# A change to a kernel

A Trainium2 kernel in Tile for eight cores. Each change is traced through the code before it is run; then its result is given, and at the end why.

## The inputs

From the reference program:

~~~python
kernel_name = 'mk_macaron_d1_jaxref_r8_d34b66'
~~~

The reference program's inputs, by name, type and shape, before any split over the cores:

~~~text
L0_attn_hidden_states: bfloat16 [1, 2048, 512]
L0_attn_Wq: bfloat16 [4096, 512]
L0_attn_Wk: bfloat16 [1024, 512]
L0_attn_Wv: bfloat16 [1024, 512]
L0_attn_Wo: bfloat16 [512, 4096]
L0_attn_Wg: bfloat16 [4096, 512]
L0_attn_Win: bfloat16 [32, 512]
L0_attn_dt_bias: bfloat16 [32]
L0_attn_A_log_bias: bfloat16 [32]
L0_attn_gnorm_w: bfloat16 [128]
L0_ffn_router_weight: bfloat16 [64, 512]
L0_ffn_router_bias: bfloat16 [64]
L0_ffn_expert_bias: bfloat16 [64, 512]
~~~

## The kernel

This version passes the check below.

~~~python
import numpy as np
import ml_dtypes
import concourse.bass as bass
import concourse.tile as tile
from concourse import mybir
BF = mybir.dt.bfloat16
F32 = mybir.dt.float32
ACT = mybir.ActivationFunctionType
ALU = mybir.AluOpType
PSUM = bass.MemoryType.PSUM
DRAM = bass.MemoryType.DRAM
GROUPS = [list(range(8))]
CORES = ("core_a", "core_b", "hbm")
P = 128
HID = 512
L = 2048
NCH = 16
NH = 4
def input_shard_spec():
    return {
        "L0_attn_Wq": (CORES, None),
        "L0_attn_Wk": (CORES, None),
        "L0_attn_Wv": (CORES, None),
        "L0_attn_Wg": (CORES, None),
        "L0_attn_Win": (CORES, None),
        "L0_attn_dt_bias": (CORES,),
        "L0_attn_A_log_bias": (CORES,),
        "L0_attn_Wo": (None, CORES),
    }
def _tables():
    inv = 1.0 / 10000.0 ** (np.arange(0, P, 2, dtype=np.float32) / P)
    ang = np.arange(L, dtype=np.float32)[None, :] * inv.astype(np.float32)[:, None]
    cos = np.concatenate([np.cos(ang), np.cos(ang)], 0)
    sin = np.concatenate([-np.sin(ang), np.sin(ang)], 0)
    idx = np.arange(P)
    b16 = lambda a: np.ascontiguousarray(a.astype(ml_dtypes.bfloat16))
    sel = np.zeros((P, 8, P), np.float32)
    for n in range(8):
        for s in range(8):
            for t in range(16):
                sel[s * 16 + t, n, n * 16 + t] = 1.0
    return dict(
        cs=b16(np.stack([cos, sin], 1)),
        ident=b16(np.eye(P)),
        ident32=np.eye(P, dtype=np.float32),
        ones=b16(np.full((P, P), 1.0 / P)),
        sel=b16(sel),
        tri=(idx[:, None] <= idx[None, :]).astype(np.float32),
        one32=np.ones((P, P), np.float32),
        mask=np.where(idx[None, :] >= idx[:, None], 0.0, -1e30).astype(np.float32),
    )
def kernel(tc: tile.TileContext, ins: dict, outs: list) -> None:
    from contextlib import ExitStack
    nc = tc.nc
    out = outs[0]
    x_d = ins["L0_attn_hidden_states"]
    with ExitStack() as es:
        const = es.enter_context(tc.tile_pool(name="const", bufs=1))
        big = es.enter_context(tc.tile_pool(name="big", bufs=1))
        work = es.enter_context(tc.tile_pool(name="work", bufs=2))
        small = es.enter_context(tc.tile_pool(name="small", bufs=4))
        psum = es.enter_context(tc.tile_pool(name="psum", bufs=1, space=PSUM))
        dram = es.enter_context(tc.tile_pool(name="dram", bufs=1, space=DRAM))
        def pst(tag, bufs, shape=(P, 512), dt=F32):
            return psum.tile(list(shape), dt, name="ps_" + tag, tag=tag, bufs=bufs)
        ET = mybir.EngineType
        es.enter_context(
            tc.manual_schedule(engines={ET.Activation, ET.PE, ET.DVE, ET.Pool})
        )
        nc.scalar.preload_act_table_set("natural_log_exp_and_others")
        pid = nc.sync.partition_id()
        xv = x_d.rearrange("o (a n r t) h -> (o r) a n t h", a=2, n=8, r=8, t=16)
        xb = []
        for a in range(2):
            t = big.tile([P, HID], BF, name=f"xb{a}")
            nc.sync.dma_start(
                out=t[:],
                in_=xv[bass.ds(pid, 1), a].rearrange("o n t h -> (o n) t h"),
            )
            xb.append(t)
        tab = _tables()
        def load_const(name, dt, q):
            arr = tab[name]
            d = nc.inline_tensor(arr, name=f"c_{name}")
            t = const.tile(list(arr.shape), dt, name=name)
            q.dma_start(out=t[:], in_=d[:])
            return t
        def load_in(name, shape, src, q=nc.sync):
            t = const.tile(shape, BF, name=name)
            q.dma_start(out=t[:], in_=src)
            return t
        def load_w(key, rows):
            nt = rows // P
            tag = {"Wq": "ktok", "Wg": "vtok", "Wo": "gate"}.get(key, "raw_" + key)
            t = big.tile([P, nt, HID], BF, name="raw_" + key, tag=tag, bufs=4 if tag == "gate" else 1)
            nc.sync.dma_start(
                out=t[:], in_=ins["L0_attn_" + key].rearrange("(a p) h -> p a h", p=P)
            )
            return t
        ident = load_const("ident", BF, nc.gpsimd)
        rw = load_in("rw", [64, HID], ins["L0_ffn_router_weight"][:, :])
        rb = load_in("rb", [1, 64], ins["L0_ffn_router_bias"][:].unsqueeze(0))
        eb = load_in("eb", [64, HID], ins["L0_ffn_expert_bias"][:, :])
        wv = load_w("Wv", 128)
        win = load_in("raw_Win", [NH, HID], ins["L0_attn_Win"][:, :])
        wk = load_w("Wk", 128)
        wq = load_w("Wq", 512)
        wg = load_w("Wg", 512)
        gw = load_in("gw", [P, 1], ins["L0_attn_gnorm_w"][:].unsqueeze(1))
        alog = load_in("alog", [P, NH], ins["L0_attn_A_log_bias"][:].partition_broadcast(P))
        dtb = load_in("dtb", [P, NH], ins["L0_attn_dt_bias"][:].partition_broadcast(P))
        wo = load_w("Wo", 512)
        tri = load_const("tri", F32, nc.gpsimd)
        one32 = load_const("one32", F32, nc.gpsimd)
        ident32 = load_const("ident32", F32, nc.gpsimd)
        ones = load_const("ones", BF, nc.gpsimd)
        mask = load_const("mask", F32, nc.gpsimd)
        cs_t = load_const("cs", BF, nc.sync)
        sel = load_const("sel", BF, nc.sync)
        onesrow = const.tile([1, P], BF, name="onesrow")
        nc.vector.memset(onesrow[:], 1.0)
        eps = const.tile([P, 1], F32, name="eps")
        nc.vector.memset(eps[:], 1e-5)
        sl = lambda i: slice(i * P, (i + 1) * P)
        rot = [0]
        def alt(shape=(P, 512), dt=F32):
            tags = [("y", 2), ("s", 1), ("c", 1), ("ss", 1), ("y", 2), ("o", 1)]
            t = tags[rot[0] % 6]
            rot[0] += 1
            return pst(t[0], t[1], shape, dt)
        rwT = const.tile([P, 4, 64], BF, name="rwT")
        pt = alt((P, 4, 64), BF)
        for kt in range(4):
            nc.tensor.transpose(pt[:, kt, :], rw[:, sl(kt)], ident[:64, :64])
        nc.scalar.copy(rwT[:], pt[:])
        def ln_stats(src, nm, n=P):
            st = small.tile([P, 6], F32, name="st", tag="st")
            nc.vector.bn_stats(st[:n], src)
            mv = small.tile([P, 2], F32, name="mv", tag="mv")
            nc.vector.bn_aggr(mv[:n], st[:n])
            rs = small.tile([P, 1], F32, name="rs", tag="rs")
            nc.scalar.activation(rs[:n], mv[:n, 1:2], ACT.Ln, bias=eps[:n])
            nc.scalar.activation(rs[:n], rs[:n], ACT.Exp, scale=-0.5)
            return mv, rs
        def normed_T(src, mv, rs, dst, n=P):
            h = work.tile([P, HID], BF, name="h", tag="h")
            nc.vector.tensor_scalar(
                h[:n], src, mv[:n, 0:1], rs[:n], op0=ALU.subtract, op1=ALU.mult
            )
            p = pst("proj", 2, (P, 4, P), BF)
            for kt in range(4):
                nc.tensor.transpose(p[:, kt, :n], h[:n, sl(kt)], ident[:n, :n])
            nc.vector.tensor_copy(dst, p[:, :, :n])
        def ffn_steps(src, dst, n=P):
            mv, rs = ln_stats(src, "f", n)
            yield
            hT = work.tile([P, 4, P], BF, name="hT", tag="hT")
            normed_T(src, mv, rs, hT[:, :, :n], n)
            yield
            pl = pst("proj", 2, (P, 64))
            for kt in range(4):
                nc.tensor.matmul(
                    pl[:n], hT[:, kt, :n], rwT[:, kt, :], start=kt == 0, stop=False
                )
            nc.tensor.matmul(pl[:n], onesrow[:, :n], rb[:], start=False, stop=True)
            m8 = small.tile([P, 8], F32, name="m8", tag="m8")
            nc.vector.max(m8[:n], pl[:n])
            nm = small.tile([P, 1], F32, name="nm", tag="nm")
            nc.vector.tensor_scalar(nm[:n], m8[:n, 0:1], -1.0, None, op0=ALU.mult)
            ex = small.tile([P, 64], F32, name="ex", tag="ex", bufs=2)
            z = small.tile([P, 1], F32, name="z", tag="z")
            nc.scalar.activation(ex[:n], pl[:n], ACT.Exp, bias=nm[:n], accum_out=z[:n])
            yield
            w = small.tile([P, 64], BF, name="w", tag="w")
            ws = small.tile([P, 1], F32, name="ws", tag="ws")
            nc.vector.scalar_tensor_tensor(
                w[:n], pl[:n], m8[:n, 7:8], ex[:n], op0=ALU.is_ge, op1=ALU.mult,
                accum_out=ws[:n],
            )
            s2 = small.tile([P, 1], F32, name="s2", tag="s2")
            nc.vector.tensor_scalar(z[:n], z[:n], 2.0, None, op0=ALU.mult)
            nc.vector.reciprocal(s2[:n], z[:n])
            pw = pst("proj", 2, (64, P), BF)
            nc.tensor.transpose(pw[:, :n], w[:n], ident[:n, :n])
            wT = small.tile([64, P], BF, name="wT", tag="wT")
            nc.vector.tensor_copy(wT[:, :n], pw[:, :n])
            u = small.tile([P, 1], F32, name="u", tag="u")
            nc.vector.scalar_tensor_tensor(
                u[:n], ws[:n], s2[:n], rs[:n], op0=ALU.mult, op1=ALU.mult
            )
            c = small.tile([P, 1], F32, name="c", tag="c")
            nc.vector.tensor_scalar(
                c[:n], mv[:n, 0:1], u[:n], -1.0, op0=ALU.mult, op1=ALU.mult
            )
            nc.vector.tensor_scalar(u[:n], u[:n], 1.0, None, op0=ALU.add)
            t = work.tile([P, HID], F32, name="t", tag="fft", bufs=1)
            nc.vector.tensor_scalar(t[:n], src, u[:n], c[:n], op0=ALU.mult, op1=ALU.add)
            yield
            pm = pst("proj", 2)
            nc.tensor.matmul(pm[:n], wT[:, :n], eb[:], start=True, stop=True)
            nc.vector.scalar_tensor_tensor(
                dst, pm[:n], s2[:n], t[:n], op0=ALU.mult, op1=ALU.add
            )
        def exchange(cc, k, dst, src, pattern, repeat):
            kw = dict(repeat=pattern) if repeat else dict(rearrange=pattern)
            inc = cc.remote_dma_broadcast_einops(dst, src, remote_sem=cc.sems[k], **kw)
            cc.wait_inc(cc.sems[k], inc, acquire=[dst])
        evs = [big.tile([P, 8, 4, P], BF, name=f"ev{a}", tag=f"ev{a}") for a in range(2)]
        every = [big.tile([P, 4, 8, P], BF, name=f"hc{a}", tag=f"hc{a}") for a in range(2)]
        x1 = [big.tile([P, HID], F32, name=f"x1_{a}") for a in range(2)]
        x1c = big.tile([32, HID], F32, name="x1c")
        cc1 = es.enter_context(ExitStack())
        ccg = cc1.enter_context(
            tc.collective(replica_groups=GROUPS, shared_outs=[e[:] for e in evs], sems=2)
        )
        def pre(a):
            t = x1[a]
            yield from ffn_steps(xb[a][:], t[:])
            mv, rs = ln_stats(t[:], "n")
            yield
            hn = work.tile([P, 4, P], BF, name="hn", tag="hn")
            normed_T(t[:], mv, rs, hn[:])
            exchange(ccg, a, evs[a][:], hn[:], "R p k f -> S p R k f", True)
            yield
        def wT4(dst, srcs, scale=None):
            p = alt((P, 4, P), BF)
            for i, s in enumerate(srcs):
                nc.tensor.transpose(p[:, i, :], s, ident[:])
            if scale is None:
                nc.scalar.copy(dst, p[:])
            else:
                nc.scalar.activation(dst, p[:], ACT.Copy, scale=scale)
        wvT = const.tile([P, 4, 132], BF, name="wvT")
        wkT = const.tile([P, 4, P], BF, name="wkT")
        wgT = const.tile([P, NH, 4, P], BF, name="wgT")
        wqT = const.tile([P, NH, 4, P], BF, name="wqT")
        woT = const.tile([P, NH, HID], BF, name="woT")
        gw32 = const.tile([P, 1], F32, name="gw32")
        nA = const.tile([P, NH], F32, name="nA")
        def w_v():
            wT4(wvT[:, :, 0:P], [wv[:, 0, sl(k)] for k in range(4)])
            pw_ = alt((P, 4, NH), BF)
            for kt in range(4):
                nc.tensor.transpose(pw_[:, kt, :], win[:, sl(kt)], ident[:NH, :NH])
            nc.scalar.copy(wvT[:, :, P : P + NH], pw_[:])
        def w_k():
            wT4(wkT[:], [wk[:, 0, sl(k)] for k in range(4)])
        def w_g(h):
            wT4(wgT[:, h], [wg[:, h, sl(k)] for k in range(4)])
        def w_q(h):
            wT4(wqT[:, h], [wq[:, h, sl(k)] for k in range(4)])
        def w_o(h):
            wT4(
                woT[:, h, :].rearrange("p (a b) -> p a b", a=4),
                [wo[:, k, sl(h)] for k in range(4)],
                gw32[:],
            )
        A = pre(0)
        next(A)
        next(A)
        next(A)
        w_v()
        w_k()
        w_q(0)
        next(A)
        w_q(1)
        w_q(2)
        next(A)
        B = pre(1)
        w_q(3)
        w_g(0)
        next(A)
        next(B)
        w_g(1)
        w_g(2)
        next(B)
        w_g(3)
        nc.vector.tensor_copy(gw32[:], gw[:])
        nc.scalar.activation(nA[:], alog[:], ACT.Exp)
        nc.vector.tensor_scalar(nA[:], nA[:], -1.0, None, op0=ALU.mult)
        next(B)
        next(B)
        next(B)
        def hcopy(a):
            for kt in range(4):
                nc.vector.tensor_copy(
                    every[a][:, kt].rearrange("p n (r t) -> p n r t", r=8),
                    evs[a][:, :, kt, :].rearrange("p r (n t) -> p n r t", n=8),
                )
        recv = [big.tile([P, 8, HID], BF, name=f"recv{a}") for a in range(2)]
        gate, qT, qe, vw, dec = {}, {}, {}, {}, {}
        ktok = big.tile([P, NCH, P], BF, name="ktok", tag="ktok")
        vtok = big.tile([P, NCH, P], BF, name="vtok", tag="vtok")
        bcol = big.tile([P, NCH, NH], F32, name="bcol")
        cdec = big.tile([P, NCH, NH], F32, name="cdec")
        wcol = big.tile([P, NCH, NH], F32, name="wcol")
        def grp(g, kt):
            n0 = (g % 2) * 64
            return evs[g // 2][:, :, kt, n0 : n0 + 64].rearrange(
                "p r (n t) -> p n r t", n=4
            )
        def v_dt(half):
            ev = every[half]
            zt = small.tile([P, 8, NH], F32, name="zt", tag="zt", bufs=2)
            for n2 in range(4):
                p = alt((P, 2, 256))
                for j in range(2):
                    n = n2 * 2 + j
                    for kt in range(4):
                        nc.tensor.matmul(
                            p[:, j, 0:132],
                            ev[:, kt, n, :],
                            wvT[:, kt, :],
                            start=kt == 0,
                            stop=kt == 3,
                        )
                c0 = half * 8 + n2 * 2
                nc.scalar.copy(vtok[:, c0 : c0 + 2, :], p[:, :, 0:P])
                nc.vector.tensor_tensor(
                    zt[:, n2 * 2 : n2 * 2 + 2, :],
                    p[:, :, P : P + NH],
                    dtb[:].unsqueeze(1).broadcast_to([P, 2, NH]),
                    op=ALU.add,
                )
            s32 = lambda nm: small.tile([P, 8, NH], F32, name=nm, tag=nm, bufs=2)
            yield
            na = s32("na")
            nc.vector.scalar_tensor_tensor(
                na[:], zt[:], -1.0, zt[:], op0=ALU.mult, op1=ALU.min
            )
            nc.scalar.activation(na[:], na[:], ACT.Exp)
            nc.scalar.activation(na[:], na[:], ACT.Ln, bias=1.0)
            dt = s32("dt")
            nc.vector.scalar_tensor_tensor(
                dt[:], zt[:], 0.0, na[:], op0=ALU.max, op1=ALU.add
            )
            g = s32("g")
            nc.vector.tensor_tensor(
                g[:], dt[:], nA[:].unsqueeze(1).broadcast_to([P, 8, NH]), op=ALU.mult
            )
            nc.vector.tensor_scalar(dt[:], dt[:], 1e-18, None, op0=ALU.max)
            yield
            pg = alt((P, 2, 32))
            gf = g[:].rearrange("p a b -> p (a b)")
            nc.tensor.matmul(pg[:, 0, :], tri[:], gf, start=True, stop=True)
            nc.tensor.matmul(pg[:, 1, :], one32[:], gf, start=True, stop=True)
            hs = slice(half * 8, half * 8 + 8)
            nc.scalar.activation(dt[:], dt[:], ACT.Ln)
            nc.scalar.activation(
                cdec[:, hs, :].rearrange("p a b -> p (a b)"), pg[:, 1, :], ACT.Exp
            )
            Gc = s32("Gc")
            Gf = Gc[:].rearrange("p a b -> p (a b)")
            nc.vector.tensor_copy(Gf, pg[:, 0, :])
            nc.vector.tensor_tensor(bcol[:, hs, :], dt[:], Gc[:], op=ALU.subtract)
            wl = s32("wl")
            nc.vector.tensor_tensor(
                wl[:].rearrange("p a b -> p (a b)"), pg[:, 1, :],
                bcol[:, hs, :].rearrange("p a b -> p (a b)"), op=ALU.add
            )
            nc.scalar.activation(wcol[:, hs, :], wl[:], ACT.Exp)
            yield
            pr = alt((32, P))
            nc.tensor.transpose(pr[:], Gf, ident32[:])
            grow = small.tile([32, P], F32, name="grow", tag="grow", bufs=1)
            nc.vector.tensor_copy(grow[:], pr[:])
            erow = small.tile([32, P], BF, name="erow", tag="erow", bufs=1)
            nc.scalar.activation(erow[:], pr[:], ACT.Exp)
            gd = dram.tile([32, P], F32, name=f"gd{half}")
            ed = dram.tile([32, P], BF, name=f"ed{half}")
            nc.sync.dma_start(out=gd[:], in_=grow[:])
            nc.sync.dma_start(out=ed[:], in_=erow[:])
            gb[half] = (gd, ed)
        def fetch(pair, which, store):
            if pair >= NCH // 2:
                return
            src = gb[pair // 4][which]
            rs = slice((pair % 4) * 8, (pair % 4) * 8 + 8)
            t = work.tile(
                [P, 8 * P], (F32, BF)[which], name=("Gb", "eGb")[which], tag=("Gb", "eGb")[which]
            )
            nc.sync.dma_start(
                out=t[:], in_=src[rs, :].rearrange("a b -> (a b)").partition_broadcast(P)
            )
            store[pair] = t[:].rearrange("p (n h i) -> p n h i", n=2, h=NH)
        def gate_mm(g, h):
            if g not in gate:
                gate[g] = big.tile([P, NH, 512], BF, name="gate", tag="gate", bufs=4)
            p = alt()
            for kt in range(4):
                nc.tensor.matmul(
                    p[:], wgT[:, h, kt, :], grp(g, kt), start=kt == 0, stop=kt == 3
                )
            return g, h, p
        def gate_act(g, h, p):
            nc.scalar.activation(gate[g][:, h, :], p[:], ACT.Silu)
        def gate_unit(g, h):
            gate_act(*gate_mm(g, h))
        def qk_unit(g, h, early=False):
            if g not in qT:
                qT[g] = big.tile([P, NH + 1, 512], BF, name="qT", tag="qT", bufs=3)
            raw = work.tile([P, 512], BF, name="raw", tag="raw", bufs=4)
            sw = work.tile([P, 512], BF, name="sw", tag="sw", bufs=4)
            p = alt() if early else pst("proj", 2)
            for kt in range(4):
                w = wkT[:, kt, :] if h == 4 else wqT[:, h, kt, :]
                nc.tensor.matmul(p[:], w, grp(g, kt), start=kt == 0, stop=kt == 3)
            nc.scalar.copy(raw[:], p[:])
            nc.sync.dma_start(out=sw[0:64], in_=raw[64:128])
            nc.sync.dma_start(out=sw[64:128], in_=raw[0:64])
            return g, h, raw, sw
        def rope(unit):
            g, h, raw, sw = unit
            gs = slice(g * 512, (g + 1) * 512)
            nc.vector.tensor_tensor(raw[:], raw[:], cs_t[:, 0, gs], op=ALU.mult)
            nc.vector.tensor_tensor(sw[:], sw[:], cs_t[:, 1, gs], op=ALU.mult)
            nc.vector.tensor_tensor(qT[g][:, h, :], raw[:], sw[:], op=ALU.add)
        def k_transpose(g):
            p = pst("proj", 2, (P, 4, P), BF)
            for j in range(4):
                nc.tensor.transpose(p[:, j, :], qT[g][:, NH, sl(j)], ident[:])
            nc.vector.tensor_copy(ktok[:, g * 4 : g * 4 + 4, :], p[:])
        Gbs, eGbs, gms = {}, {}, {}
        gb = [None, None]
        def p_gm(c):
            if c >= NCH:
                return
            gm = work.tile([P, NH, P], F32, name="gm", tag="gm")
            nc.gpsimd.tensor_tensor(
                gm[:],
                Gbs[c // 2][:, c % 2],
                mask[:].unsqueeze(1).broadcast_to([P, NH, P]),
                op=ALU.add,
            )
            gms[c] = gm
            if c % 2 == 1:
                fetch(c // 2 + 2, 0, Gbs)
        def a_dec(c):
            if c >= NCH:
                return
            gm = gms.pop(c)
            dec[c] = big.tile([P, NH, P], BF, name="dec", tag="dec", bufs=5)
            for h in range(NH):
                nc.scalar.activation(
                    dec[c][:, h, :], gm[:, h, :], ACT.Exp, bias=bcol[:, c, h : h + 1]
                )
        def p_vw(c):
            if c >= NCH - 1:
                return
            vw[c] = big.tile([P, NH, P], BF, name="vw", tag="vw", bufs=9)
            nc.gpsimd.tensor_tensor(
                vw[c][:],
                vtok[:, c, :].unsqueeze(1).broadcast_to([P, NH, P]),
                wcol[:, c, :].unsqueeze(2).broadcast_to([P, NH, P]),
                op=ALU.mult,
            )
        def p_qe(c):
            if c >= NCH:
                return
            if c > 0:
                qe[c] = big.tile([P, NH, P], BF, name="qe", tag="qe", bufs=3)
                nc.gpsimd.tensor_tensor(
                    qe[c][:],
                    qT[c // 4][:, 0:NH, sl(c % 4)],
                    eGbs[c // 2][:, c % 2],
                    op=ALU.mult,
                )
            if c % 2 == 1:
                fetch(c // 2 + 2, 1, eGbs)
        state = {}
        def t_scores(c):
            if c >= NCH:
                return
            cs = sl(c % 4)
            qt = qT[c // 4]
            ps = pst("s", 1, (P, NH, P))
            nc.tensor.matmul(ps[:], qt[:, NH, cs], qt[:, 0:NH, cs], start=True, stop=True)
            state["s", c] = ps
        def v_sd(c):
            if c >= NCH:
                return
            sd = work.tile([P, NH, P], BF, name="sd", tag="sd")
            nc.vector.tensor_tensor(sd[:], state.pop(("s", c))[:], dec[c][:], op=ALU.mult)
            state["sd", c] = sd
        def t_y(c):
            py = pst("y", 2, (P, NH, P))
            nc.tensor.matmul(
                py[:], vtok[:, c, :], state.pop(("sd", c))[:], start=True, stop=c == 0
            )
            if c > 0:
                sb = state["S"]
                for h in range(NH):
                    nc.tensor.matmul(
                        py[:, h, :], sb[:, h, :], qe[c][:, h, :], start=False, stop=h == NH - 1
                    )
            state["py", c] = py
        def t_cs(c):
            if c >= NCH - 1:
                return
            pc = pst("c", 1, (P, NH, P))
            nc.tensor.matmul(pc[:], ktok[:, c, :], vw[c][:], start=True, stop=True)
            state["pc"] = pc
        def p_S(c):
            if c >= NCH - 1 or c == 0:
                return
            tmp = work.tile([P, NH, P], F32, name="tmp", tag="tmp", bufs=1)
            nc.gpsimd.tensor_tensor(
                tmp[:],
                state["S"][:],
                cdec[:, c, :].unsqueeze(2).broadcast_to([P, NH, P]),
                op=ALU.mult,
            )
            state["tmp"] = tmp
        def v_S(c):
            if c >= NCH - 1:
                return
            pc = state.pop("pc")
            sb = work.tile([P, NH, P], BF, name="sb", tag="sb")
            if c == 0:
                nc.vector.tensor_copy(sb[:], pc[:])
            else:
                nc.vector.tensor_tensor(sb[:], pc[:], state.pop("tmp")[:], op=ALU.add)
            state["S"] = sb
        def a_sq(c):
            sq = work.tile([P, NH, P], BF, name="sq", tag="sq")
            nc.scalar.activation(sq[:], state["py", c][:], ACT.Square)
            state["sq", c] = sq
        def v_yg(c):
            yg = work.tile([P, NH, P], BF, name="yg", tag="yg")
            nc.vector.tensor_tensor(
                yg[:], state.pop(("py", c))[:], gate[c // 4][:, :, sl(c % 4)], op=ALU.mult
            )
            state["yg", c] = yg
        def t_ss(c):
            pss = pst("ss", 1, (P, NH, P))
            nc.tensor.matmul(
                pss[:], ones[:], state.pop(("sq", c))[:], start=True, stop=True
            )
            state["ss", c] = pss
        def a_rr(c):
            lt = work.tile([P, NH, P], F32, name="lt", tag="lt", bufs=1)
            nc.scalar.activation(lt[:], state.pop(("ss", c))[:], ACT.Ln, bias=eps[:])
            rr = work.tile([P, NH, P], BF, name="rr", tag="rr")
            nc.scalar.activation(rr[:], lt[:], ACT.Exp, scale=-0.5)
            state["rr", c] = rr
        def v_yn(c):
            if c < 0:
                return
            yg = state["yg", c]
            nc.vector.tensor_tensor(yg[:], yg[:], state.pop(("rr", c))[:], op=ALU.mult)
        def t_o(c):
            if c < 0:
                return
            yg = state.pop(("yg", c))
            po = pst("o", 1)
            for h in range(NH):
                nc.tensor.matmul(
                    po[:], yg[:, h, :], woT[:, h, :], start=h == 0, stop=h == NH - 1
                )
            state["po", c] = po
        def a_ob(c):
            if c < 0:
                return
            if c % 2 == 0:
                state["o"] = work.tile([P, 2, HID], BF, name="ob", tag="ob")
            nc.scalar.copy(state["o"][:, c % 2, :], state.pop(("po", c))[:])
        def send(c, lone=False):
            if c < 0 or (c % 2 == 0 and not lone):
                return
            n = c % 8
            lo = n if lone else n - 1
            exchange(
                cc,
                c - 7 if lone else c // 2,
                recv[c // 8][:, lo : n + 1, :],
                state["o"][:, lo % 2 : n % 2 + 1, :],
                "R (S t) c f -> S (R t) c f",
                False,
            )
        ov = out.rearrange("o (a n r t) h -> (o a) n t r h", a=2, n=8, r=8, t=16)
        def finish_steps(a, n0, n1, res, k):
            np_ = (n1 - n0) * 16
            pa = pst("proj", 2)
            for n in range(n0, n1):
                nc.tensor.matmul(
                    pa[:np_],
                    sel[:, n - n0, :np_],
                    recv[a][:, n, :],
                    start=n == n0,
                    stop=n == n1 - 1,
                )
            x2 = work.tile([P, HID], F32, name="x2", tag="x2", bufs=2)
            nc.vector.tensor_tensor(x2[:np_], pa[:np_], res, op=ALU.add)
            yield
            ob = work.tile([P, HID], BF, name="fo", tag="fo", bufs=2)
            yield from ffn_steps(x2[:np_], ob[:np_], np_)
            dst = fin[a][n0 * 16 : n1 * 16]
            exchange(cc, 9 + k, dst, ob[:np_], "R p f -> S p R f", True)
            for n in range(n0, n1):
                nc.sync.dma_start(out=ov[a, n], in_=fin[a][n * 16 : (n + 1) * 16])
            yield
        pend = []
        def step_unit(g, h):
            u = qk_unit(g, h, True)
            if len(pend) > 1:
                rope(pend.pop(0))
            pend.append(u)
        hcopy(0)
        step_unit(0, 4)
        va = v_dt(0)
        next(va)
        list(B)
        step_unit(0, 0)
        next(va)
        step_unit(0, 1)
        next(va)
        step_unit(0, 2)
        list(va)
        fetch(0, 0, Gbs)
        p_gm(0)
        p_gm(1)
        step_unit(0, 3)
        fetch(0, 1, eGbs)
        cc1.close()
        nc.sync.dma_start(out=x1c[:], in_=x1[1][96:128])
        step_unit(1, 4)
        fetch(1, 0, Gbs)
        a_dec(0)
        step_unit(1, 0)
        a_dec(1)
        step_unit(1, 1)
        p_gm(2)
        for c in range(8):
            p_vw(c)
        step_unit(1, 2)
        fetch(1, 1, eGbs)
        a_dec(2)
        hcopy(1)
        step_unit(1, 3)
        vb = v_dt(1)
        next(vb)
        next(vb)
        gates = [(g, h) for g in range(4) for h in range(NH)]
        ng = lambda: gate_unit(*gates.pop(0))
        gq = []
        for _ in range(1):
            gq.append(gate_mm(*gates.pop(0)))
        next(vb)
        gq.append(gate_mm(*gates.pop(0)))
        list(vb)
        gq.append(gate_mm(*gates.pop(0)))
        for u in gq:
            gate_act(*u)
        fin = [
            big.tile([P, 8, HID], BF, name=f"fin{a}", tag=f"hc{a}") for a in range(2)
        ]
        cc = es.enter_context(
            tc.collective(
                replica_groups=GROUPS,
                shared_outs=[t[:] for t in recv + fin],
                sems=12,
            )
        )
        p_gm(3)
        p_qe(0)
        p_qe(1)
        while pend:
            rope(pend.pop(0))
        for _ in range(3):
            ng()
        k_transpose(0)
        for h in range(NH):
            w_o(h)
            ng()
        t_scores(0)
        v_sd(0)
        for _ in range(3):
            ng()
        k_transpose(1)
        while gates:
            ng()
        units = [(g, h) for g in (2, 3) for h in (4, 0, 1, 2, 3)]
        nc.scalar.preload_act_table_set("natural_log_exp_and_others")
        pend = []
        fa = None
        done_k = []
        for c in range(NCH):
            t_y(c)
            t_scores(c + 1)
            t_cs(c)
            v_yn(c - 1)
            t_o(c - 1)
            p_S(c)
            a_sq(c)
            a_dec(c + 3)
            v_sd(c + 1)
            v_S(c)
            t_ss(c)
            a_ob(c - 1)
            send(c - 1)
            a_rr(c)
            v_yg(c)
            for u in pend:
                rope(u)
                if u[1] == 4:
                    done_k.append(u[0])
            pend = []
            if c < 10:
                pend.append(qk_unit(*units.pop(0)))
            if done_k and c % 4 == 2:
                k_transpose(done_k.pop(0))
            p_qe(c + 2)
            p_vw(c + 8)
            p_gm(c + 4)
            if c == 10:
                fa = finish_steps(0, 0, 8, x1[0][:], 0)
            if c >= 10:
                next(fa, None)
        list(fa)
        fb = finish_steps(1, 0, 6, x1[1][0:96], 1)
        fc = finish_steps(1, 6, 8, x1c[:], 2)
        c = NCH
        send(c - 2, True)
        v_yn(c - 1)
        next(fb)
        t_o(c - 1)
        a_ob(c - 1)
        send(c - 1, True)
        next(fb)
        next(fb)
        next(fb)
        next(fc)
        next(fb)
        next(fc)
        next(fb)
        list(fc)
        list(fb)
~~~

## The check

Each version is built for the chip and then run in the instruction-level simulator with its race detector on. The run must end, and the outputs must be finite and agree with the reference within bounds. A version can fail by a data race, a semaphore race, a deadlock, NaN or inf, wrong values, a read of memory that it has not written, or a refusal by the build. The simulator fills memory that was never written with NaN and refuses most reads of bytes that still belong to an earlier tile. Tile gives a tile its slot at its first write; tiles of one tag take their slots in the order in which the code first writes them, while other ready work may be reordered; a deadlock over slots is found when the kernel is built.

## Change 1, to the kernel above

~~~diff
--- before.py
+++ after.py
@@ -104,8 +104,8 @@
         wv = load_w("Wv", 128)
         win = load_in("raw_Win", [NH, HID], ins["L0_attn_Win"][:, :])
         wk = load_w("Wk", 128)
+        wg = load_w("Wg", 512)
         wq = load_w("Wq", 512)
-        wg = load_w("Wg", 512)
         gw = load_in("gw", [P, 1], ins["L0_attn_gnorm_w"][:].unsqueeze(1))
         alog = load_in("alog", [P, NH], ins["L0_attn_A_log_bias"][:].partition_broadcast(P))
         dtb = load_in("dtb", [P, NH], ins["L0_attn_dt_bias"][:].partition_broadcast(P))
@@ -150,7 +150,7 @@
             p = pst("proj", 2, (P, 4, P), BF)
             for kt in range(4):
                 nc.tensor.transpose(p[:, kt, :n], h[:n, sl(kt)], ident[:n, :n])
-            nc.vector.tensor_copy(dst, p[:, :, :n])
+            (nc.scalar.copy if n == P else nc.vector.tensor_copy)(dst, p[:, :, :n])
         def ffn_steps(src, dst, n=P):
             mv, rs = ln_stats(src, "f", n)
             yield
@@ -193,7 +193,7 @@
                 c[:n], mv[:n, 0:1], u[:n], -1.0, op0=ALU.mult, op1=ALU.mult
             )
             nc.vector.tensor_scalar(u[:n], u[:n], 1.0, None, op0=ALU.add)
-            t = work.tile([P, HID], F32, name="t", tag="fft", bufs=1)
+            t = work.tile([P, HID], F32, name="t", tag="fft", bufs=2)
             nc.vector.tensor_scalar(t[:n], src, u[:n], c[:n], op0=ALU.mult, op1=ALU.add)
             yield
             pm = pst("proj", 2)
@@ -255,32 +255,29 @@
                 [wo[:, k, sl(h)] for k in range(4)],
                 gw32[:],
             )
-        A = pre(0)
-        next(A)
-        next(A)
-        next(A)
-        w_v()
-        w_k()
-        w_q(0)
-        next(A)
-        w_q(1)
-        w_q(2)
-        next(A)
-        B = pre(1)
-        w_q(3)
-        w_g(0)
-        next(A)
-        next(B)
-        w_g(1)
-        w_g(2)
-        next(B)
-        w_g(3)
+        A, B = pre(0), pre(1)
+        for fill in (
+            [],
+            [w_v, w_k],
+            [lambda: w_g(0), lambda: w_g(1)],
+            [lambda: w_g(2), lambda: w_g(3)],
+            [lambda: w_q(0), lambda: w_q(1)],
+        ):
+            next(A)
+            next(B)
+            for f in fill:
+                f()
+        list(A)
+        list(B)
+        nc.sync.dma_start(out=x1c[:], in_=x1[1][96:128])
         nc.vector.tensor_copy(gw32[:], gw[:])
         nc.scalar.activation(nA[:], alog[:], ACT.Exp)
         nc.vector.tensor_scalar(nA[:], nA[:], -1.0, None, op0=ALU.mult)
-        next(B)
-        next(B)
-        next(B)
+        for h in (2, 3):
+            w_q(h)
+        for h in range(NH):
+            w_o(h)
+        cc1.close()
         def hcopy(a):
             for kt in range(4):
                 nc.vector.tensor_copy(
@@ -299,31 +296,30 @@
             return evs[g // 2][:, :, kt, n0 : n0 + 64].rearrange(
                 "p r (n t) -> p n r t", n=4
             )
-        def v_dt(half):
-            ev = every[half]
-            zt = small.tile([P, 8, NH], F32, name="zt", tag="zt", bufs=2)
-            for n2 in range(4):
-                p = alt((P, 2, 256))
-                for j in range(2):
-                    n = n2 * 2 + j
-                    for kt in range(4):
-                        nc.tensor.matmul(
-                            p[:, j, 0:132],
-                            ev[:, kt, n, :],
-                            wvT[:, kt, :],
-                            start=kt == 0,
-                            stop=kt == 3,
-                        )
-                c0 = half * 8 + n2 * 2
-                nc.scalar.copy(vtok[:, c0 : c0 + 2, :], p[:, :, 0:P])
-                nc.vector.tensor_tensor(
-                    zt[:, n2 * 2 : n2 * 2 + 2, :],
-                    p[:, :, P : P + NH],
-                    dtb[:].unsqueeze(1).broadcast_to([P, 2, NH]),
-                    op=ALU.add,
-                )
-            s32 = lambda nm: small.tile([P, 8, NH], F32, name=nm, tag=nm, bufs=2)
-            yield
+        zt = small.tile([P, NCH, NH], F32, name="zt", tag="zt", bufs=1)
+        def v_dt(n2):
+            p = alt((P, 2, 256))
+            c0 = n2 * 2
+            for j in range(2):
+                for kt in range(4):
+                    nc.tensor.matmul(
+                        p[:, j, 0:132],
+                        every[c0 // 8][:, kt, c0 % 8 + j, :],
+                        wvT[:, kt, :],
+                        start=kt == 0,
+                        stop=kt == 3,
+                    )
+            nc.scalar.copy(vtok[:, c0 : c0 + 2, :], p[:, :, 0:P])
+            nc.vector.tensor_tensor(
+                zt[:, c0 : c0 + 2, :],
+                p[:, :, P : P + NH],
+                dtb[:].unsqueeze(1).broadcast_to([P, 2, NH]),
+                op=ALU.add,
+            )
+        def dt_chain():
+            W = NCH * NH
+            s32 = lambda nm: small.tile([P, NCH, NH], F32, name=nm, tag=nm, bufs=1)
+            fl = lambda t: t[:].rearrange("p a b -> p (a b)")
             na = s32("na")
             nc.vector.scalar_tensor_tensor(
                 na[:], zt[:], -1.0, zt[:], op0=ALU.mult, op1=ALU.min
@@ -336,46 +332,37 @@
             )
             g = s32("g")
             nc.vector.tensor_tensor(
-                g[:], dt[:], nA[:].unsqueeze(1).broadcast_to([P, 8, NH]), op=ALU.mult
+                g[:], dt[:], nA[:].unsqueeze(1).broadcast_to([P, NCH, NH]), op=ALU.mult
             )
             nc.vector.tensor_scalar(dt[:], dt[:], 1e-18, None, op0=ALU.max)
             yield
-            pg = alt((P, 2, 32))
-            gf = g[:].rearrange("p a b -> p (a b)")
-            nc.tensor.matmul(pg[:, 0, :], tri[:], gf, start=True, stop=True)
-            nc.tensor.matmul(pg[:, 1, :], one32[:], gf, start=True, stop=True)
-            hs = slice(half * 8, half * 8 + 8)
+            pg = alt((P, 2, W))
+            nc.tensor.matmul(pg[:, 0, :], tri[:], fl(g), start=True, stop=True)
+            Gc = s32("Gc")
+            nc.vector.tensor_copy(fl(Gc), pg[:, 0, :])
+            nc.tensor.matmul(pg[:, 1, :], one32[:], fl(g), start=True, stop=True)
             nc.scalar.activation(dt[:], dt[:], ACT.Ln)
-            nc.scalar.activation(
-                cdec[:, hs, :].rearrange("p a b -> p (a b)"), pg[:, 1, :], ACT.Exp
-            )
-            Gc = s32("Gc")
-            Gf = Gc[:].rearrange("p a b -> p (a b)")
-            nc.vector.tensor_copy(Gf, pg[:, 0, :])
-            nc.vector.tensor_tensor(bcol[:, hs, :], dt[:], Gc[:], op=ALU.subtract)
-            wl = s32("wl")
-            nc.vector.tensor_tensor(
-                wl[:].rearrange("p a b -> p (a b)"), pg[:, 1, :],
-                bcol[:, hs, :].rearrange("p a b -> p (a b)"), op=ALU.add
-            )
-            nc.scalar.activation(wcol[:, hs, :], wl[:], ACT.Exp)
-            yield
-            pr = alt((32, P))
-            nc.tensor.transpose(pr[:], Gf, ident32[:])
-            grow = small.tile([32, P], F32, name="grow", tag="grow", bufs=1)
+            nc.scalar.activation(fl(cdec), pg[:, 1, :], ACT.Exp)
+            yield
+            pr = alt((W, P))
+            nc.tensor.transpose(pr[:], fl(Gc), ident32[:])
+            grow = small.tile([W, P], F32, name="grow", tag="grow", bufs=1)
             nc.vector.tensor_copy(grow[:], pr[:])
-            erow = small.tile([32, P], BF, name="erow", tag="erow", bufs=1)
+            erow = small.tile([W, P], BF, name="erow", tag="erow", bufs=1)
             nc.scalar.activation(erow[:], pr[:], ACT.Exp)
-            gd = dram.tile([32, P], F32, name=f"gd{half}")
-            ed = dram.tile([32, P], BF, name=f"ed{half}")
             nc.sync.dma_start(out=gd[:], in_=grow[:])
             nc.sync.dma_start(out=ed[:], in_=erow[:])
-            gb[half] = (gd, ed)
+            nc.vector.tensor_tensor(bcol[:], dt[:], Gc[:], op=ALU.subtract)
+            wl = s32("wl")
+            nc.vector.tensor_tensor(fl(wl), pg[:, 1, :], fl(bcol), op=ALU.add)
+            nc.scalar.activation(wcol[:], wl[:], ACT.Exp)
+        gd = dram.tile([NCH * NH, P], F32, name="gd")
+        ed = dram.tile([NCH * NH, P], BF, name="ed")
         def fetch(pair, which, store):
             if pair >= NCH // 2:
                 return
-            src = gb[pair // 4][which]
-            rs = slice((pair % 4) * 8, (pair % 4) * 8 + 8)
+            src = (gd, ed)[which]
+            rs = slice(pair * 8, pair * 8 + 8)
             t = work.tile(
                 [P, 8 * P], (F32, BF)[which], name=("Gb", "eGb")[which], tag=("Gb", "eGb")[which]
             )
@@ -421,7 +408,6 @@
                 nc.tensor.transpose(p[:, j, :], qT[g][:, NH, sl(j)], ident[:])
             nc.vector.tensor_copy(ktok[:, g * 4 : g * 4 + 4, :], p[:])
         Gbs, eGbs, gms = {}, {}, {}
-        gb = [None, None]
         def p_gm(c):
             if c >= NCH:
                 return
@@ -447,7 +433,7 @@
         def p_vw(c):
             if c >= NCH - 1:
                 return
-            vw[c] = big.tile([P, NH, P], BF, name="vw", tag="vw", bufs=9)
+            vw[c] = big.tile([P, NH, P], BF, name="vw", tag="vw", bufs=6)
             nc.gpsimd.tensor_tensor(
                 vw[c][:],
                 vtok[:, c, :].unsqueeze(1).broadcast_to([P, NH, P]),
@@ -605,52 +591,20 @@
             if len(pend) > 1:
                 rope(pend.pop(0))
             pend.append(u)
+        gates = [(g, h) for g in range(4) for h in range(NH)]
+        def ng(n=1):
+            for _ in range(n):
+                gate_unit(*gates.pop(0))
         hcopy(0)
+        ng(2)
+        for n2 in range(4):
+            v_dt(n2)
+        ng(2)
+        hcopy(1)
+        ng(2)
         step_unit(0, 4)
-        va = v_dt(0)
-        next(va)
-        list(B)
-        step_unit(0, 0)
-        next(va)
-        step_unit(0, 1)
-        next(va)
-        step_unit(0, 2)
-        list(va)
-        fetch(0, 0, Gbs)
-        p_gm(0)
-        p_gm(1)
-        step_unit(0, 3)
-        fetch(0, 1, eGbs)
-        cc1.close()
-        nc.sync.dma_start(out=x1c[:], in_=x1[1][96:128])
-        step_unit(1, 4)
-        fetch(1, 0, Gbs)
-        a_dec(0)
-        step_unit(1, 0)
-        a_dec(1)
-        step_unit(1, 1)
-        p_gm(2)
-        for c in range(8):
-            p_vw(c)
-        step_unit(1, 2)
-        fetch(1, 1, eGbs)
-        a_dec(2)
-        hcopy(1)
-        step_unit(1, 3)
-        vb = v_dt(1)
-        next(vb)
-        next(vb)
-        gates = [(g, h) for g in range(4) for h in range(NH)]
-        ng = lambda: gate_unit(*gates.pop(0))
-        gq = []
-        for _ in range(1):
-            gq.append(gate_mm(*gates.pop(0)))
-        next(vb)
-        gq.append(gate_mm(*gates.pop(0)))
-        list(vb)
-        gq.append(gate_mm(*gates.pop(0)))
-        for u in gq:
-            gate_act(*u)
+        for n2 in range(4, 8):
+            v_dt(n2)
         fin = [
             big.tile([P, 8, HID], BF, name=f"fin{a}", tag=f"hc{a}") for a in range(2)
         ]
@@ -661,26 +615,46 @@
                 sems=12,
             )
         )
-        p_gm(3)
+        ng(5)
+        step_unit(0, 0)
+        ng(5)
+        nc.scalar.preload_act_table_set("natural_log_exp_and_others")
+        va = dt_chain()
+        next(va)
+        step_unit(0, 1)
+        step_unit(0, 2)
+        next(va)
+        step_unit(0, 3)
+        list(va)
+        for p_ in range(2):
+            fetch(p_, 0, Gbs)
+            fetch(p_, 1, eGbs)
+        for c in range(2):
+            p_vw(c)
+        p_gm(0)
+        p_gm(1)
+        step_unit(1, 4)
+        step_unit(1, 0)
+        p_vw(2)
+        p_vw(3)
+        step_unit(1, 1)
+        k_transpose(0)
+        t_scores(0)
+        a_dec(0)
+        step_unit(1, 2)
+        a_dec(1)
+        v_sd(0)
+        p_gm(2)
         p_qe(0)
         p_qe(1)
+        step_unit(1, 3)
+        a_dec(2)
+        p_gm(3)
+        p_vw(4)
         while pend:
             rope(pend.pop(0))
-        for _ in range(3):
-            ng()
-        k_transpose(0)
-        for h in range(NH):
-            w_o(h)
-            ng()
-        t_scores(0)
-        v_sd(0)
-        for _ in range(3):
-            ng()
         k_transpose(1)
-        while gates:
-            ng()
         units = [(g, h) for g in (2, 3) for h in (4, 0, 1, 2, 3)]
-        nc.scalar.preload_act_table_set("natural_log_exp_and_others")
         pend = []
         fa = None
         done_k = []
@@ -710,7 +684,7 @@
             if done_k and c % 4 == 2:
                 k_transpose(done_k.pop(0))
             p_qe(c + 2)
-            p_vw(c + 8)
+            p_vw(c + 5)
             p_gm(c + 4)
             if c == 10:
                 fa = finish_steps(0, 0, 8, x1[0][:], 0)
~~~

### Trace

1. The diff, in order.
 - `wg` is loaded before `wq` (tags vtok and ktok).
 - `normed_T` evacuates its `proj` bank on ScalarE when `n == P`.
 - Tag `fft` goes from 1 to 2 slots.
 - `pre(0)` and `pre(1)` advance together. `x1c`, `w_q(2)`, `w_q(3)`, all `w_o` and `cc1.close()` follow them.
 - `v_dt` handles one chunk pair per call, and `zt` is one [P,16,4] tile.
 - `dt_chain` computes all 16 chunks. `pg` is [P,2,64], `pr` is [64,P], and `gd`/`ed` are single 64-row DRAM tiles. `fetch` uses rows `pair * 8`.
 - `gb` is removed, `vw` drops from 9 to 6 slots, and `p_vw(c + 8)` becomes `p_vw(c + 5)`.
 - The prelude is reordered, with the gates first.

2. Weight loads. Each raw tile is still written by its own DMA. `vtok` takes the slot of `wg`, and its first write is `nc.scalar.copy(vtok...)` in `v_dt`. All four `w_g` run earlier, in the fill list. `ktok` takes the slot of `wq`, whose reads end at `w_q(3)`, before `k_transpose(0)`. Tag `gate` has 4 slots: `wo` holds one, `gate[0..2]` take three, and `gate[3]` needs the release of `wo`. The four `w_o(h)` are written before any gate, so that closes.

3. `nc.scalar.copy` from PSUM. The Trainium skill (PSUM) lets ScalarE read PSUM in any dtype; the destination is bf16 SBUF. It waits on transposes that wait on `h`, which waits on `rs` from earlier ACT instructions. No later ACT work is needed. In the tail, `np_` is 96 or 32, so VectorE keeps that copy.

4. Interleaved `pre`. `ffn_steps` has four yields and the fifth `next` ends after `ln_stats(t[:], "n")`. Five loop trips match, and `list(A)` and `list(B)` run the normalisation and the exchange. Are the slots enough? `mv` and `rs` are used as A f, B f, A n, B n: four of four. `ex` has 2, `fft` now 2, `h`, `hT` and `hn` 2. In `proj` (2), `pl` of A and `pl` of B hold both slots across the third yield. On trip four, A's `w` instruction reads `pl` for the last time before `pw` needs a slot, and B does the same after. DVE reaches A's `w` without needing `pw`. No cycle.

5. Fills. `w_v`, `w_k`, `w_g(0..3)` and `w_q(0..3)` occur once each. `gw32` is written by `tensor_copy(gw32[:], gw[:])` before the `w_o` calls that use it as scale. `nA` is set before `dt_chain`.

6. `cc1.close()`. Both exchanges, with `wait_inc(..., acquire=[dst])`, are issued before it. The reads of `evs` come after; in the earlier version `hcopy(1)` and the gate matmuls also read `evs` after the close. The code of the collective's exit is not printed, so nothing is rested on it beyond that. `x1c` copies `x1[1][96:128]` after B has written it.

7. `hcopy`, `v_dt` and `fin`. `hcopy(0)` precedes `v_dt(0..3)`, which use `every[0]` with chunk indices 0 to 7. `hcopy(1)` precedes `v_dt(4..7)`; for n2=7, c0=14, giving `every[1]` index 6 and 7. `fin` shares tags hc0 and hc1 and is created after the last read of `every`. `zt` columns 0..15 are all written before `na` reads them.

8. Gates: 2+2+2+5+5 = 16, the length of the list. All Silu activations precede the second table preload, and no Silu follows.

9. `dt_chain`. Is the second `start=True` matmul harmful to `pg[:, 0, :]`? The skill's PSUM page says `first_mm` clears bits and not data, and the result is not accumulated again. `Gc` reads column block 0 while PE writes block 1 of the same bank; Tile serialises a same-bank pair of engines. `bcol` uses `dt` after `ACT.Ln`, since both are in program order on one tile. `wl` takes one PSUM input and one SBUF input. The transpose of [128,64] fp32 gives [64,128], matching `pr`, `grow` and `gd`.

10. PSUM tags by counting `alt` calls: `rwT` 0, `w_v` 1-2, `w_k` 3, `w_g` 4-7, `w_q` 8-11, `w_o` 12-15, gates 16-17, `v_dt` 18-21, gates 22-25, unit (0,4) 26, `v_dt` 27-30, gates 31-35, unit (0,0) 36, gates 37-41, units 42 and 43, `pg` 44 (c), unit (0,3) 45 (ss), `pr` 46 (y), (1,4) 47 (o), (1,0) 48 (y), (1,1) 49 (s), (1,2) 50 (c), (1,3) 51 (ss). Does a unit take bank s while `ps` of `t_scores(0)` waits for `v_sd(0)`? After `t_scores(0)` only 50 and 51 come, on c and ss. `pg` is last read by `wl`, before 50. Closed.

11. Rope order. `step_unit` ropes with a lag of two. After the eighth unit (1,1), six are roped: (0,4), (0,0) to (0,3), (1,4). `k_transpose(0)` and `t_scores(0)` need the first five only. `p_qe(1)` likewise reads `qT[0]`. `k_transpose(1)` and later reads of `qT[1]` follow `while pend`. Three live units fit the four `raw`/`sw` slots.

12. Fetches. Row `c*4+h` of `gd` gives eight rows per pair, and pair 7 ends at 64. `Gb` has two slots, for pairs 0 and 1; `p_gm(1)` fetches pair 2 after both readers of pair 0 are written. `p_gm(3)` fetches pair 3, and `p_gm(4)` at c=0 has pair 2, fetched by `p_gm(1)`. `p_qe(1)` fetches pair 2 of `eGb`, and `p_qe(3)` at c=1 fetches pair 3.

13. `gm` has 2 slots: 0 and 1, then `p_gm(2)` after `a_dec(0)`, `p_gm(3)` after `a_dec(1)`. `a_dec(3)` at c=0 finds `gm` 3. `dec` has five slots, enough for 0 to 3 live.

14. `vw`. The prelude writes 0..4. Trip c=0 writes 5, the sixth slot. Trip 1 writes 6, needing `vw[0]`, last read by `t_cs(0)`. Trip 9 writes 14, the last used by `t_cs(14)`. Every index is written before its read.

15. Space: `vw` loses 3 KiB per partition and `fft` gains 2 KiB. The `s32` tiles of `dt_chain` double in size but halve in slots. PSUM tags still sum to eight banks.

16. Weighing. No fault stands. The riskiest new access is `t_scores(0)`/`v_sd(0)` among remaining `alt()` units, which the count in step 10 closes, and `pg` held across a yield, closed by the rotation to ss and y. The forecast is a pass, with the unprinted collective exit the residual doubt.

Verdict before the run: it passes the check (chance of passing: 85 in 100).

### Result

The version passed the check.

## Why change 1 passed

A near version deadlocked:

~~~text
concourse.bass_interp.DeadlockException: Deadlock detected!
Tile t_308 (needed by I-309, InstTensorScalarPtr from kernel.py::197) is waiting for a slot of tag 'fft' of pool 'work' (bufs=1); all of that tag's slots are held by t_291.
If the tiles on a line above must be live at the same time, raise bufs= for their tag or give some of them another tag.
Core 0, ins I-324, InstTensorScalarPtr from kernel.py::201 deadlocked waiting for instruction I-309, InstTensorScalarPtr from kernel.py::197 to start in instruction I-324
Core 0, ins I-326, InstBNStats from kernel.py::138 deadlocked waiting for instruction I-324, InstTensorScalarPtr from kernel.py::201 to complete in instruction I-326
[cut]
~~~

From that version to this one:

~~~diff
--- before.py
+++ after.py
@@ -194,5 +194,5 @@
             )
             nc.vector.tensor_scalar(u[:n], u[:n], 1.0, None, op0=ALU.add)
-            t = work.tile([P, HID], F32, name="t", tag="fft", bufs=1)
+            t = work.tile([P, HID], F32, name="t", tag="fft", bufs=2)
             nc.vector.tensor_scalar(t[:n], src, u[:n], c[:n], op0=ALU.mult, op1=ALU.add)
             yield
~~~

The change runs `pre(0)` and `pre(1)` in step. On trip four `next(A)` writes A's `t`, then `next(B)` writes B's. A's `t` is read last by `nc.vector.scalar_tensor_tensor(dst, pm[:n], s2[:n], t[:n], ...)`, which is written in trip five, after B's write. Both are VectorE instructions under `tc.manual_schedule`, so that engine keeps the written order.

With `bufs=1`, B's write needs the slot that A's `t` holds, and A's read, which would free it, stands behind B's write. The near version's message shows this: t_308, needed by I-309, waits for `fft` held by t_291; I-324 waits for I-309 to start; the BNStats I-326 waits for I-324. The tiles are likely B's and A's, and I-324 likely A's read.

`tag="fft", bufs=2` gives each its own slot. That is the only line by which the two versions differ. The rule, from the message and the code: tiles live at the same time need that many slots.

In the original kernel one slot was enough, because A had six `next` calls, past its read, before the first `next(B)`. In the tail, the sixth `next(fb)` reads its `t` before `list(fc)` writes another, so one slot would serve there too (not run alone).

On a chip. No chip run of this version is shown, and a pass in the simulator leaves that open.

The trace in hindsight. The forecast was right. Step 4 decided it: it counts the interleaved trips and sets "`fft` now 2" against two live `t` tiles. It did not work out the cycle that a single slot gives, and step 16 named `t_scores(0)` and `pg` as the riskiest access instead, while the near run shows `fft` breaking. Recounted, the sums hold: 16 gates, `alt` calls 0 to 51, six roped units after (1,1), `vw` down 3 KiB, eight PSUM banks. Step 3 left out `fa`: its `np_` is 128, so its `normed_T` copy also moves to ScalarE, inside the main loop. Step 6 noted that the exit of the collective is not printed, and step 16 kept it as the residual doubt; the simulator pass settles that doubt for the check.

To carry over. When two generators that ran one after the other are advanced in step under a manual schedule, count for each tag the tiles whose first write comes before the other's last read on the same engine. The tag needs at least that many slots.
